# Raising the number of first-pass score tiles run ahead across the batch boundary from four to six, with their exponentials, maxima and statistics moved to match

A Trainium2 kernel in raw Bass, reviewed for correctness before it was run.

## The reference

~~~python
import numpy as np
import jax
import jax.numpy as jnp
def _softmax(x, axis=-1):
    return jax.nn.softmax(x, axis=axis)
def _gelu(x):
    return jax.nn.gelu(x, approximate=True)
def _silu(x):
    return jax.nn.silu(x)
def _sigmoid(x):
    return jax.nn.sigmoid(x)
def _layernorm(x, axis=-1, eps=1e-05):
    m = jnp.mean(x, axis=axis, keepdims=True)
    v = jnp.var(x, axis=axis, keepdims=True)
    return (x - m) / jnp.sqrt(v + eps)
def _scatter_add(tgt, idx, src, axis=0):
    return tgt.at[idx].add(src)
def _segment_sum(src, seg, n):
    return jax.ops.segment_sum(src, seg, n)
kernel_name = 'mk_flamingo_gated_d1_seqx_r2_7198af'
def setup_inputs(seed: int=0):
    np.random.seed(seed)
    _w = jnp.asarray
    def _rec_inputs():
        import jax
        import jax.numpy as jnp
        _rk = jax.random.key(seed)
        x = -0.0005207 + 1.001 * jax.random.normal(jax.random.fold_in(_rk, 1), (8, 512, 512), jnp.float32)
        _lenS = 512 - jax.random.randint(jax.random.fold_in(_rk, 7), (8,), 0, max(1, 512 // 4) + 1, jnp.int32)
        _lenS2 = 512 - jax.random.randint(jax.random.fold_in(_rk, 8), (8,), 0, max(1, 512 // 4) + 1, jnp.int32)
        _ctx_1024P = jax.random.normal(jax.random.fold_in(_rk, 11), (8, 16, 512), jnp.float32)
        _ctx_1024c = jax.random.dirichlet(jax.random.fold_in(_rk, 511), 0.3 * jnp.ones((16,), jnp.float32), (8, 512))
        _ctx_1024t = jnp.einsum('bsk,bkd->bsd', _ctx_1024c, _ctx_1024P)
        _ctx_1024t = _ctx_1024t * jax.lax.rsqrt(jnp.mean(jnp.square(_ctx_1024t)) + 1e-12) * 0.953939
        ctx_1024 = -0.000514642 + 1.00011 * (_ctx_1024t + 0.3 * jax.random.normal(jax.random.fold_in(_rk, 611), (8, 512, 512), jnp.float32))
        _g = jax.random.normal(jax.random.fold_in(_rk, 9001), (2, 1), jnp.float32)
        _g = jnp.sign(_g) * jnp.maximum(jnp.abs(_g), 1.0) + (_g == 0) * 1.0
        g_xattn = _g[0]
        g_ffn = _g[1]
        return (x, ctx_1024, g_xattn, g_ffn)
    x, ctx_1024, g_xattn, g_ffn = _rec_inputs()
    def _L0_xattn_setup():
        import jax, jax.numpy as jnp
        import numpy as np
        import math
        B, S, D, H = (1, 1024, 512, 16)
        DK = D // H
        DH = 64
        LOG_T_MIN = math.log(0.1)
        LOG_T_MAX = math.log(10.0)
        def _linear(x, W, b):
            return x @ W.T + b
        key = jax.random.key(seed)
        ks = jax.random.split(key, 20)
        p = 0.02
        return {'query': jax.random.normal(ks[0], (B, S, D), jnp.float32), 'key': jax.random.normal(ks[1], (B, S, D), jnp.float32), 'value': jax.random.normal(ks[2], (B, S, D), jnp.float32), 'Wq': jax.random.normal(ks[3], (D, D), jnp.float32) * p, 'bq': jax.random.normal(ks[4], (D,), jnp.float32) * p, 'Wk': jax.random.normal(ks[5], (D, D), jnp.float32) * p, 'bk': jax.random.normal(ks[6], (D,), jnp.float32) * p, 'Wv': jax.random.normal(ks[7], (D, D), jnp.float32) * p, 'bv': jax.random.normal(ks[8], (D,), jnp.float32) * p, 'Wo': jax.random.normal(ks[9], (D, D), jnp.float32) * p, 'bo': jax.random.normal(ks[10], (D,), jnp.float32) * p, 'w1': jax.random.normal(ks[11], (DH, 3), jnp.float32) * 0.3, 'b1': jax.random.normal(ks[12], (DH,), jnp.float32) * 0.1, 'w2': jax.random.normal(ks[13], (DH, DH), jnp.float32) * 0.1, 'b2': jax.random.normal(ks[14], (DH,), jnp.float32) * 0.1, 'w3': jax.random.normal(ks[15], (1, DH), jnp.float32) * 0.1, 'b3': jnp.full((1,), (LOG_T_MIN + LOG_T_MAX) / 2, jnp.float32)}
    _L0_xattn_all = _L0_xattn_setup()
    _L0_xattn_in = {k: v for k, v in _L0_xattn_all.items() if k in ('Wq', 'bq', 'Wk', 'bk', 'Wv', 'bv', 'Wo', 'bo', 'w1', 'b1', 'w2', 'b2', 'w3', 'b3')}
    del _L0_xattn_all
    def _L0_ffn_setup():
        import jax, jax.numpy as jnp
        import numpy as np
        EMBED_DIM = 512
        HIDDEN = 4 * EMBED_DIM
        BATCH, SEQ = (4, 2048)
        EPS = 1e-05
        def _quant_weight(w):
            s = jnp.clip(jnp.mean(jnp.abs(w)), EPS, None)
            wq = jnp.clip(jnp.round(w / s), -1.0, 1.0) * s
            return w + jax.lax.stop_gradient(wq - w)
        def _quant_act(x):
            scale = 127.0 / jnp.clip(jnp.max(jnp.abs(x), axis=-1, keepdims=True), EPS, None)
            xq = jnp.clip(jnp.round(x * scale), -128.0, 127.0) / scale
            return x + jax.lax.stop_gradient(xq - x)
        def _bitlinear(x, w):
            return jnp.einsum('bsi,oi->bso', _quant_act(x), _quant_weight(w))
        key = jax.random.key(seed)
        k1, k2, k3 = jax.random.split(key, 3)
        x = jax.random.normal(k1, (BATCH, SEQ, EMBED_DIM), dtype=jnp.float32)
        w1 = jax.random.normal(k2, (HIDDEN, EMBED_DIM), dtype=jnp.float32) * (1.0 / np.sqrt(EMBED_DIM))
        w2 = jax.random.normal(k3, (EMBED_DIM, HIDDEN), dtype=jnp.float32) * (1.0 / np.sqrt(HIDDEN))
        return {'x': x, 'w1': w1, 'w2': w2}
    _L0_ffn_all = _L0_ffn_setup()
    _L0_ffn_in = {k: v for k, v in _L0_ffn_all.items() if k in ('w1', 'w2')}
    del _L0_ffn_all
    return {'x': x, 'ctx_1024': ctx_1024, 'g_xattn': g_xattn, 'g_ffn': g_ffn, 'L0_xattn_Wq': _L0_xattn_in['Wq'], 'L0_xattn_bq': _L0_xattn_in['bq'], 'L0_xattn_Wk': _L0_xattn_in['Wk'], 'L0_xattn_bk': _L0_xattn_in['bk'], 'L0_xattn_Wv': _L0_xattn_in['Wv'], 'L0_xattn_bv': _L0_xattn_in['bv'], 'L0_xattn_Wo': _L0_xattn_in['Wo'], 'L0_xattn_bo': _L0_xattn_in['bo'], 'L0_xattn_w1': _L0_xattn_in['w1'], 'L0_xattn_b1': _L0_xattn_in['b1'], 'L0_xattn_w2': _L0_xattn_in['w2'], 'L0_xattn_b2': _L0_xattn_in['b2'], 'L0_xattn_w3': _L0_xattn_in['w3'], 'L0_xattn_b3': _L0_xattn_in['b3'], 'L0_ffn_w1': _L0_ffn_in['w1'], 'L0_ffn_w2': _L0_ffn_in['w2']}
def reference(x, ctx_1024, g_xattn, g_ffn, L0_xattn_Wq, L0_xattn_bq, L0_xattn_Wk, L0_xattn_bk, L0_xattn_Wv, L0_xattn_bv, L0_xattn_Wo, L0_xattn_bo, L0_xattn_w1, L0_xattn_b1, L0_xattn_w2, L0_xattn_b2, L0_xattn_w3, L0_xattn_b3, L0_ffn_w1, L0_ffn_w2):
    import jax
    import jax.numpy as jnp
    def _L0_xattn_ref(query, key, value, Wq, bq, Wk, bk, Wv, bv, Wo, bo, w1, b1, w2, b2, w3, b3):
        import jax, jax.numpy as jnp
        import numpy as np
        import math
        B, S, D, H = (1, 1024, 512, 16)
        DK = D // H
        DH = 64
        LOG_T_MIN = math.log(0.1)
        LOG_T_MAX = math.log(10.0)
        def _linear(x, W, b):
            return x @ W.T + b
        b, sq, d = query.shape
        sk = key.shape[1]
        h, dk = (H, DK)
        Q = _linear(query, Wq, bq).reshape(b, sq, h, dk).transpose(0, 2, 1, 3)
        K = _linear(key, Wk, bk).reshape(b, sk, h, dk).transpose(0, 2, 1, 3)
        V = _linear(value, Wv, bv).reshape(b, sk, h, dk).transpose(0, 2, 1, 3)
        qk = jnp.einsum('bhqd,bhkd->bhqk', Q, K)
        scores = qk / math.sqrt(dk)
        mean_sim = scores.mean(axis=(-2, -1))
        max_sim = scores.max(axis=-1).mean(axis=-1)
        probs = jax.nn.softmax(scores, axis=-1)
        entropy_proxy = jnp.var(probs, axis=-1, ddof=1).mean(axis=-1)
        feats = jnp.stack([mean_sim, max_sim, entropy_proxy], axis=-1)
        hidden = jax.nn.gelu(_linear(feats, w1, b1), approximate=False)
        hidden = jax.nn.gelu(_linear(hidden, w2, b2), approximate=False)
        log_t = jnp.clip(_linear(hidden, w3, b3), LOG_T_MIN, LOG_T_MAX)
        t = jnp.exp(log_t)[..., None]
        attn_scores = qk / (2.0 * t)
        attn = jax.nn.softmax(attn_scores, axis=-1)
        attn = jnp.nan_to_num(attn, nan=0.0)
        out = jnp.einsum('bhqk,bhkd->bhqd', attn, V)
        out = out.transpose(0, 2, 1, 3).reshape(b, sq, d)
        return _linear(out, Wo, bo)
    def _L0_ffn_ref(x, w1, w2):
        import jax, jax.numpy as jnp
        import numpy as np
        EMBED_DIM = 512
        HIDDEN = 4 * EMBED_DIM
        BATCH, SEQ = (4, 2048)
        EPS = 1e-05
        def _quant_weight(w):
            s = jnp.clip(jnp.mean(jnp.abs(w)), EPS, None)
            wq = jnp.clip(jnp.round(w / s), -1.0, 1.0) * s
            return w + jax.lax.stop_gradient(wq - w)
        def _quant_act(x):
            scale = 127.0 / jnp.clip(jnp.max(jnp.abs(x), axis=-1, keepdims=True), EPS, None)
            xq = jnp.clip(jnp.round(x * scale), -128.0, 127.0) / scale
            return x + jax.lax.stop_gradient(xq - x)
        def _bitlinear(x, w):
            return jnp.einsum('bsi,oi->bso', _quant_act(x), _quant_weight(w))
        h = jax.nn.gelu(_bitlinear(x, w1), approximate=False)
        return _bitlinear(h, w2)
    x = x + jnp.tanh(g_xattn[0]) * _L0_xattn_ref(_layernorm(x, axis=-1), ctx_1024, ctx_1024, L0_xattn_Wq, L0_xattn_bq, L0_xattn_Wk, L0_xattn_bk, L0_xattn_Wv, L0_xattn_bv, L0_xattn_Wo, L0_xattn_bo, L0_xattn_w1, L0_xattn_b1, L0_xattn_w2, L0_xattn_b2, L0_xattn_w3, L0_xattn_b3)
    x = x + jnp.tanh(g_ffn[0]) * _L0_ffn_ref(_layernorm(x, axis=-1), L0_ffn_w1, L0_ffn_w2)
    return x
_drawn_inputs = setup_inputs
def setup_inputs(seed=0):
    import zlib
    import numpy as np
    out = dict(_drawn_inputs(seed))
    spreads = {}
    factors = {'L0_xattn_Wq': 3.041,
     'L0_xattn_bq': 8.0,
     'L0_xattn_Wk': 3.024,
     'L0_xattn_bk': 8.0,
     'L0_xattn_bv': 6.191,
     'L0_xattn_bo': 3.188,
     'L0_xattn_w1': 8.0,
     'L0_xattn_b1': 8.0,
     'L0_xattn_w2': 8.0,
     'L0_xattn_b2': 8.0,
     'L0_xattn_w3': 8.0}
    for name, (base, spread) in spreads.items():
        noise = np.random.default_rng([zlib.crc32(name.encode()), seed]).standard_normal(out[name].shape)
        drawn = base * np.exp(spread * noise) if base else spread * noise
        out[name] = jnp.asarray(drawn.astype(out[name].dtype))
    for name, factor in factors.items():
        out[name] = (out[name] * factor).astype(out[name].dtype)
    return out
~~~

## The kernel before

This version passed the check below.

Parts that the change does not touch are left out, as marked.

~~~python
import math
from contextlib import ExitStack
import concourse.bass as bass
from concourse import mybir
F32 = mybir.dt.float32
F16 = mybir.dt.float16
F8 = mybir.dt.float8e4
ALU = mybir.AluOpType
ACT = mybir.ActivationFunctionType
AX = mybir.AxisListType
P = 128
B, S, D = 8, 512, 512
H, DK = 16, 32
HID = 2048
DH = 64
T = S // P
C = D // P
KC = HID // P
NB = HID // S
G4 = P // DK
EPS = 1e-5
WSCALE = 64.0
QSCALE = 1.0 / math.sqrt(DK)
LOG_T_MIN, LOG_T_MAX = math.log(0.1), math.log(10.0)
SHIFT = 3 * DK
MAGIC = float(3 * 2 ** 22 + 0x6600)
OFFSET = 1536.0
SETS = C * T
A_PLAN = (40, (2, 2, 2, 2, 1, 1, 1, 1, 1, 1, 1, 1, 2, 2, 2, 2))
A_PLAN_0 = (16, (4, 4, 4, 4, 0, 0, 0, 0, 4, 4, 4, 4, 4, 4, 4, 4))
A_HEAD = 4
A_PLAN_7 = (48, (3, 3, 3, 3, 2, 2, 0, 0, 0, 0, 0, 0, 0, 0, 0, 0))
X_ORDER = (2, 3, 0, 1)
X_STATS_AT = (8, 13)
NORM_AT = ((0, 3), (1, 0), (1, 2))
A_BANKS, E_SLOTS, E_LATE, S_LATE = 4, 3, 1, 2
EARLY = A_BANKS
def by_act(i, k):
    return isinstance(i, int) and (i == 0 and k % T == T - 1 and C <= k // T < 3 * C or i == 7 and k >= H * T - 3 * T)
BY_ACT = {b: sum(by_act(b, k) for k in range(H * T)) for b in (0, 7)}
assert all(sets + sum(dense) == H * T for sets, dense in (A_PLAN_0, A_PLAN, A_PLAN_7))
LINKS_NORM, LINKS_W, LINKS_M, LINKS_F = 3 * C, 6, 11, 5 * T
LINKS_END = 12
LINKS_POOL, LINKS_ACT = 13, 3
LOWEST = -3.0e38
BIAS_STEPS = 5
SETUP_STEPS = G4 + 6
MAGNITUDE_ORDER = (0, 1, 6, 4, 2, 3, 5, 7)
MAGNITUDES_AT = {2: 4, 5: 2, 7: 3, 9: 5, 12: 7}
SUMS_AT, TOTALS_AT, SCALES_AT, SCALES_BESIDE = {9: 0, 14: 1}, {11: 0, 15: 1}, {12: 0}, {0: 1}
SIGNS_AT, SIGNS_BESIDE = {13: 0, 15: 1}, {0: 6, 1: 7, 2: 4, 3: 5}
TERNARY_AT, TERNARY_BESIDE = {14: 0}, {0: 1, 1: 6, 2: 7, 3: 4, 2 * C: 5}
FIRST_V_AT = {1: 2, 3: 3}
POOL_CHUNKS, DVE_CHUNKS = (3, 2), (0, 1, 6, 7, 4, 5)
class Turn:
    def __init__(self, step, first):
        self.step, self.first = step, first
    def __add__(self, n):
        return Turn(self.step, self.first + n)
    def __sub__(self, n):
        return Turn(self.step, self.first - n)
    def __mul__(self, n):
# ... lines 63 to 83 left out
def bank_uses(setup, has_p, has_b, has_a):
    def some(stage, count, present=True):
        return [(stage, k) for k in range(count)] if present else []
    uses = some("S", 2, setup == 0) + some("K", C, has_p) + some("W", T, has_b)
    if setup == 0:
# ... lines 89 to 109 left out
USES = {-1: bank_uses(-1, True, False, False), 0: bank_uses(0, True, False, True),
        1: bank_uses(None, True, True, True), 7: bank_uses(None, False, True, True),
        8: bank_uses(None, False, True, False)}
USES_ALL = len(USES[1])
MM = 4
assert USES_ALL % MM == 0
UNUSED = -(len(USES[-1]) + len(USES[0])) % MM
STARTS = {-1: UNUSED, 0: UNUSED + len(USES[-1]), 1: UNUSED + len(USES[-1]) + len(USES[0])}
# ... lines 118 to 136 left out
def iterations(eng, waits, body):
# ... lines 138 to 145 left out
    body(8, 0)
def stages(i):
    if isinstance(i, int):
        return 0 <= i < B, 1 <= i <= B, i + 1 < B
    return True, True, True
def flamingo_kernel(nc, x, ctxT, g_xattn, g_ffn, WqT, bq, WkT, bk, WvT, bv, WoT, bo,
                    w1T, b1, w2T, b2, w3T, b3, f1T, f2T, out):
    with ExitStack() as ctx:
        def sb(name, shape, dt=F32):
            return ctx.enter_context(nc.sbuf_tensor(name, shape, dt))
        def sem(name):
            return ctx.enter_context(nc.semaphore(name))
# ... lines 158 to 246 left out
        def bank(name):
            return ctx.enter_context(nc.psum_tensor(name, [P, S], F32))
        a_ps = [bank(f"a_ps{n}") for n in range(A_BANKS)]
        b_ps = [bank(f"b_ps{n}") for n in range(2)]
        o_ps, z_ps = bank("o_ps"), bank("z_ps")
# ... lines 252 to 282 left out
        b_exp = per_batch("b_exp", H * T)
        set_used = per_batch("set_used", SETS)
        o_full = per_batch("o_full", C)
        o_out = per_batch("o_out", C)
# ... lines 287 to 301 left out
        rstd1_done = per_batch("rstd1_done", 2)
        x_norm = per_batch("x_norm", T)
        x_hi_done = per_batch("x_hi_done", T)
        x_lo_done = per_batch("x_lo_done", T)
        c_half = per_batch("c_half", C)
        c_done = per_batch("c_done", C)
        qk_done = per_batch("qk_done", 2 * C)
        qk_lo_done = per_batch("qk_lo_done", 2 * C)
        m_link = per_batch("m_link", LINKS_M)
        feat_done = per_batch("feat_done", 1)
        pool_link, inv_done, act_pool = sem("pool_link"), sem("inv_done"), sem("act_pool")
        logt_done = per_batch("logt_done", 1)
        expt_done = per_batch("expt_done", 1)
        inv2t_done = per_batch("inv2t_done", 1)
        f_link = per_batch("f_link", LINKS_F)
        hq_done = per_batch("hq_done", T)
        def slot_of(n):
            return (n % G4) * C + n // G4
        def a_plan(i):
            return {0: A_PLAN_0, 7: A_PLAN_7}[i] if isinstance(i, int) else A_PLAN
        def dense_tiles(i, point):
            sets, dense = a_plan(i)
            first = sets + sum(dense[:point])
            return range(first, first + dense[point])
        def set_tiles(i, s):
            sets = a_plan(i)[0]
            first = sets * s // SETS
            count = sets * (s + 1) // SETS - first
            return {g: first + n for n, g in enumerate({1: (1,), 2: (0, 2), 3: (0, 1, 2)}[count])}
        block = ctx.enter_context(nc.Block())
        @block.sync
        def _(sp):
            sp_waits = Waits(sp, stood)
            def at(b):
                return b if isinstance(b, int) else sp_waits.turn * b.step + b.first
            def load_x(b, n):
                if n < 2:
                    sp_waits.wait_ge(c_done, nth(b, C, C - 1 + n))
                else:
                    sp_waits.wait_ge(x_lo_done, nth(b, T, n - 1))
                t = X_ORDER[n]
                sp.dma_start(cin[:, n % 2, :], x[at(b), t * P:(t + 1) * P, :]).then_inc(x_in[n % 2], 16)
            def load_c(b, c):
                if c >= 2:
                    sp_waits.wait_ge(c_done, nth(b, C, c - 1))
                elif not (isinstance(b, int) and b == 1):
                    sp_waits.wait_ge(x_lo_done, nth(b - 1, T, 3 + c))
                else:
                    sp_waits.wait_ge(c_done, nth(0, C, c + 1))
                sp.dma_start(cin[:, c % 2, :], ctxT[at(b), c * P:(c + 1) * P, :]) \
                    .then_inc(c_in[c % 2], 16)
            def load_res(b):
                sp_waits.wait_ge(out_done, (b + 1) * 16 * T)
# ... lines 355 to 404 left out
            def body(i, par):
                has_a, has_b, has_p = stages(i)
                first = isinstance(i, int) and i == -1
                if isinstance(i, int) and i == 0:
# ... lines 409 to 465 left out
        SMALL_LOADS = 8 * 16
        @block.gpsimd
        def _(pool):
# ... lines 469 to 497 left out
            def make_ternary(n):
# ... lines 499 to 504 left out
                for m in range(4):
# ... lines 506 to 513 left out
                    pool_waits.wait_ge(tern_step, step + 2)
                    pool.tensor_tensor(dst[:, part], high, w[:, part], ALU.subtract, saturate=False).then_inc(tern_step, 1)
                pool_waits.wait_ge(tern_step, step + 3)
                pool.sem_inc(tern_pool, 1)
# ... lines 518 to 595 left out
            def body(i, par):
                has_a, has_b, has_p = stages(i)
                first, second = (isinstance(i, int) and i == n for n in (-1, 0))
                def split_qk(n):
# ... lines 600 to 664 left out
        def _(act):
# ... lines 666 to 674 left out
            def sign(n):
# ... lines 676 to 678 left out
                nc.scalar.activation(dst, f_from[n], ACT.Sign, bias=whalf[:, 1, k:k + 1], scale=1.0,
                                     saturate=False) \
                    .then_inc(tern_sign, 1)
            def magnitudes(n):
# ... lines 683 to 687 left out
            def first_exp(b, k):
# ... lines 689 to 693 left out
                at = slot_of(n) * T + t
                nc.scalar.activation(etile[:, k % E_SLOTS, :], a_ps[k % A_BANKS][:, :], ACT.Exp,
                                     bias=nmax[:, slot_of(n), t:t + 1], scale=1.0,
                                     accum_out=stat[:, at, 1:2] if by_act(b, k) else None).then_inc(a_exp, 1)
            def squares_by(b, k):
                return (BY_ACT[0] if b > 0 else 0) + sum(by_act(b, n) for n in range(k + 1))
            def square(b, k):
                at = slot_of(k // T) * T + k % T
                act_waits.wait_ge(a_exp, nth(b, H * T, k + 1))
                nc.scalar.activation(etile[:, k % E_SLOTS, :], etile[:, k % E_SLOTS, :], ACT.Square,
                                     accum_out=stat[:, at, 2:3]).then_inc(squared, 1)
            def late_exp(b, k):
                if k >= E_LATE:
                    first_exp(b, k - E_LATE)
                if k > E_LATE and by_act(b, k - E_LATE - 1):
                    square(b, k - E_LATE - 1)
                if k == H * T - 1:
                    for late in range(H * T - E_LATE, H * T):
                        first_exp(b, late)
                    for late in range(H * T - E_LATE - 1, H * T):
                        if by_act(b, late):
                            square(b, late)
            def second_exp(b, s, g):
                slot = slot_of(G4 * (s // T) + g)
                act_waits.wait_ge(b_full, nth(b, H * T, G4 * s + g + 1))
                if s == 0 and g == 0:
                    act_waits.wait_ge(inv2t_done, nth(b, 1, 1))
                if g == 0:
                    act_waits.wait_ge(set_used, nth(b, SETS, s - 1))
                nc.scalar.activation(probs[:, (s + 1) % 2, g, :], b_ps[g % 2][:, :], ACT.Exp,
                                     scale=inv2t[:, slot:slot + 1]).then_inc(b_exp, 1)
            def body(i, par):
                has_a, has_b, has_p = stages(i)
                for s in range(SETS):
                    for g in range(G4):
                        if has_b:
                            second_exp(i - 1, s, g)
                        if has_a and g - 1 in set_tiles(i, s):
                            late_exp(i, set_tiles(i, s)[g - 1])
                    if has_a and G4 - 1 in set_tiles(i, s):
                        late_exp(i, set_tiles(i, s)[G4 - 1])
                    if isinstance(i, int) and i == 0 and s in MAGNITUDES_AT:
                        magnitudes(MAGNITUDES_AT[s])
                    if isinstance(i, int) and i == 0 and s in FIRST_V_AT:
                        t = FIRST_V_AT[s]
                        bank_n, before = mm_use(-1, "V", t)
                        act_waits.wait_ge(mm_full[bank_n], before + 1)
                        nc.scalar.activation(vbuf[0][:, t, :], mm_ps[bank_n][:, :], ACT.Copy,
                                             scale=1.0 / WSCALE).then_inc(mm_free[bank_n], 1)
                    if isinstance(i, int) and i == 0 and s in SIGNS_AT:
                        sign(SIGNS_AT[s])
                def tiles_a(point):
                    for k in dense_tiles(i, point) if has_a else ():
                        late_exp(i, k)
                def qk_out(n, stage):
                    kq = 1 if n < C else 0
                    bank_n, before = mm_use(i, stage, n % C)
                    act_waits.wait_ge(mm_full[bank_n], before + 1)
                    if n >= 2:
                        act_waits.wait_ge(qk_lo_done, nth(i + 1, 2 * C, n - 1))
                    bias, scale = bqk[:, kq, n % C:n % C + 1], (1.0 if kq else QSCALE) / WSCALE
                    nc.scalar.activation(qk32[:, n % 2, :], mm_ps[bank_n][:, :], ACT.Identity, bias=bias, scale=scale,
                                         accum_out=qksum[1 - par][:, kq * C + n % C:kq * C + n % C + 1]) \
# ... lines 757 to 772 left out
                for t in range(T):
                    for k in dense_tiles(i, C + t) if has_a else ():
                        if has_b and not has_p and k == H * T - 1:
                            turned_xq(0)
                            turned_xq(1)
                        late_exp(i, k)
                def x_out():
                    for n in range(T):
# ... lines 781 to 876 left out
        def _(dve):
# ... lines 878 to 888 left out
            def weight_lo(n, name):
                dve_waits.wait_ge(w_hi_done, n + 1)
                vec.scalar_tensor_tensor(out=w_lo[name][:, :, :].rearrange("p c n -> p (c n)"),
                                         in0=w_from[name], scalar=WSCALE,
                                         in1=w_hi[name][:, :, :].rearrange("p c n -> p (c n)"),
                                         op0=ALU.mult, op1=ALU.subtract).then_inc(w_lo_done, 1)
            def row_max(b, k):
                dve_waits.wait_ge(a_full, nth(b, H * T, k + 1))
                vec.tensor_reduce(nmax[:, slot_of(k // T), k % T:k % T + 1], a_ps[k % A_BANKS][:, :], AX.X,
                                  ALU.max, negate=True).then_inc(a_max, 1)
            def row_stat(b, k):
                if by_act(b, k):
                    return
                covered = 1
                while k + covered < H * T and by_act(b, k + covered):
                    covered += 1
                dve_waits.wait_ge(a_exp, nth(b, H * T, k + 1))
                vec.bn_stats(stat[:, slot_of(k // T) * T + k % T, :], etile[:, k % E_SLOTS, :]).then_inc(a_stat, covered)
            def stats_by_act(i):
                by_tile = stat[:, :, :].rearrange("p (g c t) f -> p g c t f", g=G4, t=T)
                own = by_tile[:, :, 1:3, T - 1, :]
                mean, mean_too, rest = (own[:, :, :, f] for f in (1, 4, 5))
                dve_waits.wait_ge(squared, BY_ACT[0])
                vec.tensor_scalar(mean, mean, 1.0 / S, None, ALU.mult).then_inc(act_link, 1)
                dve_waits.wait_ge(act_link, 1)
                vec.tensor_copy(mean_too, mean)
                vec.scalar_tensor_tensor(out=rest, in0=mean, scalar=-float(S), in1=mean,
                                         op0=ALU.mult, op1=ALU.mult).then_inc(act_link, 1)
                dve_waits.wait_ge(act_link, 2)
            def tile_a(b, k, looked=False):
                if not looked:
                    row_max(b, k)
                if k >= S_LATE:
                    row_stat(b, k - S_LATE)
            def normalise(b, G, part):
                c = Chain(dve_waits, norm_link, LINKS_NORM, b)
                c.n = 3 * G
                z_own = zrow.rearrange("p (j c) -> p j c", c=DK)[:, :, 0]
                if part == 0:
                    dve_waits.wait_ge(o_full, nth(b, C, G + 1))
                    dve_waits.wait_ge(y_done, nth(b, C, G))
                    vec.tensor_scalar(y32, o_ps[:, :], LOWEST, None, ALU.max).then_inc(o_out, 1)
                elif part == 1:
                    dve_waits.wait_ge(set_used, nth(b, SETS, T * (G + 1)))
                    vec.transpose(zrow, z_ps[:, :]).then_inc(z_out, 1)
                    dve_waits.wait_ge(z_out, nth(b, C, G + 1))
                    c.link(vec.tensor_scalar(zwide[:, :], z_own, 1e-30, None, ALU.max))
                    c.link(vec.reciprocal(zwide[:, :], zwide[:, :]))
                    c.link(vec.scalar_tensor_tensor(out=zinv[:, :], in0=z_own, scalar=0.0, in1=zwide[:, :],
                                                    op0=ALU.is_ge, op1=ALU.mult))
                else:
                    vec.transpose(zrow, zinv[:, :].unsqueeze(2).broadcast_to([P, S // DK, DK])) \
                        .then_inc(zrow_done, 1)
            def features(b, par):
                c = Chain(dve_waits, m_link, LINKS_M, b)
                dve_waits.wait_ge(a_stat, nth(b, H * T, H * T))
                total, diff, square, inv = (mstep[:, k, :] for k in range(4))
# ... lines 946 to 1043 left out
            def stat_x(b, pair):
                tiles = (2 * pair, 2 * pair + 1)
                for n in tiles:
                    dve_waits.wait_ge(x_in[n % 2], b * 32 + 16 * (pair + 1) - 32)
                for n in tiles:
                    ins = vec.bn_stats(st6[:, X_ORDER[n], :], cin[:, n % 2, :])
                ins.then_inc(p_link, 1)
                dve_waits.wait_ge(p_link, nth(b, 2, pair + 1))
                dve_waits.stand()
                for n in tiles:
                    ins = vec.bn_aggr(mv1[:, X_ORDER[n], :], st6[:, X_ORDER[n], :])
                ins.then_inc(mv1_done, 1)
            def temperature(i):
                bank_n, before = mm_use(i, "M", 3)
                dve_waits.wait_ge(mm_full[bank_n], before + 1)
                vec.tensor_scalar(logt[:, :], mm_ps[bank_n][:, 0:H], b3s[:, 0:1], LOG_T_MAX,
                                  ALU.add, ALU.min).then_inc(mm_free[bank_n], 1)
                dve_waits.wait_ge(mm_free[bank_n], before + 1)
                vec.tensor_scalar(logt[:, :], logt[:, :], LOG_T_MIN, None, ALU.max).then_inc(logt_done, 1)
            def divisor(i):
                dve_waits.wait_ge(expt_done, nth(i, 1, 1))
                vec.tensor_scalar(inv2t[:, :], expt[:, :], 0.5 / QSCALE, None, ALU.mult).then_inc(inv2t_done, 1)
            def early_max(i, tiles):
                for k in tiles if stages(i)[0] else ():
                    row_max(i, k)
            def turned_xq(i):
                for t in range(0, T, 2):
                    bank_n, before = mm_use(i, "xq", t)
                    dve_waits.wait_ge(mm_full[bank_n], before + 1)
                    vec.tensor_scalar(xqT[:, :, t * P:(t + 1) * P], mm_16[bank_n][:, 0:C, :], OFFSET, None,
                                      ALU.subtract).then_inc(mm_free[bank_n], 1)
            def scale_h(i, t):
                b = i - 1
                c = Chain(dve_waits, f_link, LINKS_F, b)
                c.n = 5 * t
                for n in range(NB):
                    bank_n, before = mm_use(i, f"up{t}", n)
                    dve_waits.wait_ge(mm_free[bank_n], before + 1)
                    ins = vec.tensor_reduce(hmax[:, n:n + 1], hbuf[t % 2][:, n * S:(n + 1) * S], AX.X, ALU.max,
                             apply_absolute_value=True)
                c.link(ins)
                c.link(vec.tensor_reduce(hsc[:, 0:1], hmax[:, :], AX.X, ALU.max))
                c.link(vec.tensor_scalar(hsc[:, 1:2], hsc[:, 0:1], EPS, None, ALU.max))
                vec.tensor_scalar(out_scale[:, t:t + 1], hsc[:, 1:2], s2_127[:, 0:1], None, ALU.mult)
                c.link(vec.reciprocal(hsc[:, 2:3], hsc[:, 1:2]))
                c.link(vec.tensor_scalar(hsc[:, 3:4], hsc[:, 2:3], 127.0, None, ALU.mult))
            def quantise_h(i, t):
                b = i - 1
                if t > 0:
                    bank_n, before = mm_use(i, f"turn{t - 1}", 1)
                    dve_waits.wait_ge(mm_full[bank_n], before + 1)
                elif not stages(i)[2]:
                    bank_n, before = mm_use(i, "xq", T - 1)
                    dve_waits.wait_ge(mm_full[bank_n], before + 1)
# ... lines 1098 to 1128 left out
            def make_ternary(n):
# ... lines 1130 to 1132 left out
                vec.scalar_tensor_tensor(out=dst, in0=w, scalar=whalf[:, 1, k:k + 1], in1=dst,
                                         op0=ALU.is_gt, op1=ALU.min, saturate=False).then_inc(tern_dve, 1)
            weight_lo(0, "k")
            stat_first_x()
# ... lines 1137 to 1142 left out
            vec.tensor_scalar(bias_hi, bias_row, WSCALE, None, ALU.mult).then_inc(bias_step, 1)
            dve_waits.wait_ge(bias_step, 3)
            vec.tensor_copy(bias16[0:1, :, :], bias_hi[0:1, :, :]).then_inc(bias_step, 1)
            vec.scalar_tensor_tensor(out=bias16[DK:DK + 1, :, :], in0=bias_row[DK:DK + 1, :, :], scalar=WSCALE,
                                     in1=bias_hi[DK:DK + 1, :, :], op0=ALU.mult, op1=ALU.subtract) \
                .then_inc(bias_step, 1)
            weight_lo(2, "v")
            weight_lo(3, "o")
            dve_waits.wait_ge(small_in, SMALL_LOADS)
            for f, factor in enumerate((1.0 / (S * S), -1.0 / S, 1.0 / (S * (S - 1.0) * (S / 2) ** 2))):
                vec.tensor_scalar(w1r[:, f, :], w1r[:, f, :], factor, None, ALU.mult).then_inc(setup_dve, 1)
            vec.tensor_scalar(w3s[:, :], ones32[0:DH, :], w3c[:, 0:1], None, ALU.mult).then_inc(setup_dve, 1)
            dve_waits.wait_ge(setup_tanh, 1)
            vec.tensor_scalar(tg_w[:, :], tg[:, 0:1], 1.0 / WSCALE, None, ALU.mult).then_inc(setup_dve, 1)
            vec.tensor_scalar(tg[:, 1:2], tg[:, 1:2], 1.0 / 127.0, None, ALU.mult).then_inc(setup_dve, 1)
            for count, n in enumerate(MAGNITUDE_ORDER[0:3]):
                dve_waits.wait_ge(f_in[n], 16)
                vec.tensor_reduce(wabs[:, n // 4, n % 4:n % 4 + 1], f_from[n], AX.X, ALU.add,
                                  apply_absolute_value=True).then_inc(f_abs, 1)
            def body(i, par):
                has_a, has_b, has_p = stages(i)
                second = isinstance(i, int) and i == 0
                for s in range(SETS):
                    for g in range(G4):
                        if has_a and g in set_tiles(i, s):
                            tile_a(i, set_tiles(i, s)[g], has_b and set_tiles(i, s)[g] < EARLY)
                        if has_b and (s % T, g) in NORM_AT and s >= T:
                            normalise(i - 1, s // T - 1, NORM_AT.index((s % T, g)))
                    if has_p and has_b and s in X_STATS_AT:
                        stat_x(i + 1, X_STATS_AT.index(s))
                    if second and s in SUMS_AT:
                        ternary_sum(SUMS_AT[s])
                    if second and s in SCALES_AT:
                        ternary_scale(SCALES_AT[s])
                    if second and s in TERNARY_AT:
                        make_ternary(TERNARY_AT[s])
                def tiles_a(point):
                    for k in dense_tiles(i, point) if has_a else ():
                        tile_a(i, k)
                if has_b:
                    normalise(i - 1, C - 1, 0)
                    normalise(i - 1, C - 1, 1)
                for n in range(C):
                    tiles_a(n)
                    if has_b and n == 0:
                        normalise(i - 1, C - 1, 2)
                    if second and n in SCALES_BESIDE:
                        ternary_scale(SCALES_BESIDE[n])
                    if second and n in TERNARY_BESIDE:
                        make_ternary(TERNARY_BESIDE[n])
                    if second and n % 2 == 1:
# ... lines 1194 to 1230 left out
                    tiles_a(C + 2 * T + n)
                    if has_b and has_p and n == 1:
                        turned_xq(i)
                    if second and n == 0:
                        stats_by_act(i)
                for late in range(H * T - S_LATE, H * T) if has_a else ():
                    row_stat(i, late)
                if second:
                    dve_waits.wait_ge(tern_pool, 1)
                if has_a and has_b:
                    inverse_total(i)
                elif has_a:
                    features(i, par)
                if has_b:
                    scale_h(i, 0)
                    quantise_h(i, 0)
                for t in range(T):
                    if has_b:
                        if t + 1 < T:
                            scale_h(i, t + 1)
                            quantise_h(i, t + 1)
                        turned_h(i, t, has_p)
                        if t == T - 1 and has_a:
                            divisor(i)
                            early_max(i + 1, (0, 1))
                        if t > 0:
                            result(i, t - 1)
                    if has_a and t == 2:
                        temperature(i)
                if has_a and not has_b:
                    divisor(i)
                    early_max(i + 1, (0, 1))
                if has_a:
                    early_max(i + 1, (2, 3))
                if has_b:
                    result(i, T - 1)
            iterations(dve, dve_waits, body)
        @block.tensor
        def _(pe):
            pe_waits = Waits(pe, stood)
            mat = nc.tensor.matmul
            def take(i, stage, k=0):
                bank_n, before = mm_use(i, stage, k)
                if not (isinstance(before, int) and before == 0):
                    pe_waits.wait_ge(mm_free[bank_n], before)
                return bank_n
            def drained(i, stage, k=0):
                bank_n, before = mm_use(i, stage, k)
                pe_waits.wait_ge(mm_free[bank_n], before + 1)
            def split_product(bank_n, left, right, tiles=(), bias=None):
                tiles = list(tiles)
                if tiles:
                    tiles.pop(0)()
                pairs = [(c, l, r) for c in range(C) for l, r in ((0, 0), (0, 1), (1, 0))]
                places = {len(pairs) * (n + 1) // (len(tiles) + 1): tile for n, tile in enumerate(tiles)}
                for n, (c, l, r) in enumerate(pairs):
                    if n in places:
                        places[n]()
                    ins = mat(mm_ps[bank_n][:, :], left[l](c), right[r](c),
                              start=(c, l, r) == pairs[0], stop=bias is None and (c, l, r) == pairs[-1])
                if bias is not None:
                    ins = mat(mm_ps[bank_n][:, :], ones16[:, :], bias16[:, bias, :], start=False, stop=True)
                ins.then_inc(mm_full[bank_n], 1)
            def rested(i, has_p, banks):
# ... lines 1295 to 1297 left out
            def magnitude_sum(k):
                pe_waits.wait_ge(f_sum, 2 * k + 1)
                bank_n = take(0, "S", k)
                mat(mm_ps[bank_n][:, 0:1], ones32[:, :], wsum[:, k:k + 1], start=True, stop=True) \
                    .then_inc(mm_full[bank_n], 1)
            def score_a(b, par, k):
                slot, t = slot_of(k // T), k % T
                if isinstance(b, int) and b == 0 and k == 0:
                    pe_waits.wait_ge(kst_in, 16 * 3 * G4)
                    pe_waits.wait_ge(q_first, 16 * 3 * G4)
                if isinstance(b, int) and b == 0 and k == G4 * T:
                    pe_waits.wait_ge(qst_in, 16 * 3 * G4)
                pe_waits.wait_ge(a_exp, nth(b, H * T, k + 1 - A_BANKS))
                mat(a_ps[k % A_BANKS][:, :], qst[par][0:SHIFT, slot, t * P:(t + 1) * P], kst[par][0:SHIFT, slot, :],
                    start=True, stop=True).then_inc(a_full, 1)
            def score_b(b, par, s, g):
# ... lines 1314 to 1320 left out
                if k == 0 and G > 0:
                    pe_waits.wait_ge(o_out, nth(b, C, G))
                if s == 0:
                    rested(i, has_p, [o_ps, z_ps])
                for g in range(G4):
                    n = G4 * G + g
                    ins = mat(o_ps[g * DK:(g + 1) * DK, :], vbuf[par][:, k, n * DK:(n + 1) * DK],
                              probs[:, (s + 1) % 2, g, :], start=k == 0, stop=k == T - 1)
                if k == T - 1:
                    ins.then_inc(o_full, 1)
            def denominators(b, s):
                G, k = s // T, s % T
                if k == 0 and G > 0:
                    pe_waits.wait_ge(z_out, nth(b, C, G))
                for g in range(G4):
                    ins = mat(z_ps[g * DK:(g + 1) * DK, :], ones32[:, 0:DK], probs[:, (s + 1) % 2, g, :],
                              start=k == 0, stop=k == T - 1)
                ins.then_inc(set_used, 1)
            def body(i, par):
                has_a, has_b, has_p = stages(i)
                first, second = (isinstance(i, int) and i == n for n in (-1, 0))
                for s in range(SETS):
                    for g in range(G4):
                        if has_b and s > 0:
                            score_b(i - 1, 1 - par, s, g)
                        if has_a and g in set_tiles(i, s) and not (second and set_tiles(i, s)[g] < A_HEAD) and not (has_b and set_tiles(i, s)[g] < EARLY):
                            score_a(i, par, set_tiles(i, s)[g])
                        if has_b:
                            if s > 0 and g == 1:
                                values(i, has_p, i - 1, 1 - par, s - 1)
                            if s > 0 and g == 3:
                                denominators(i - 1, s - 1)
                    if second and s in TOTALS_AT:
                        magnitude_sum(TOTALS_AT[s])
                if has_b:
                    values(i, has_p, i - 1, 1 - par, SETS - 1)
                    denominators(i - 1, SETS - 1)
                def tiles_a(point):
                    return [lambda k=k: score_a(i, par, k) for k in dense_tiles(i, point)] if has_a else []
                def alone(tiles):
                    for tile in tiles:
                        tile()
                if has_p:
                    pe_waits.wait_ge(c_done, nth(i + 1, C, C))
                    if first:
                        pe_waits.wait_ge(w_lo_done, 1)
                c_parts = [lambda c, n, x=x: x[:, c, n] for x in (c_hi, c_lo)]
                for n in range(C):
                    cols = slice(n * P, (n + 1) * P)
                    if has_b and has_p and n == 2:
                        pe_waits.wait_ge(o_out, nth(i - 1, C, C))
# ... lines 1372 to 1377 left out
                def w_part(t, chunks):
                    bank_n = take(i, "W", t) if chunks[0] == 0 else mm_use(i, "W", t)[0]
                    for c in chunks:
                        for l, r in ((0, 0), (0, 1), (1, 0)):
                            mat(mm_ps[bank_n][:, :], yT[:, l, c, t * P:(t + 1) * P], (w_hi, w_lo)[r]["o"][:, c, :],
                                start=(c, l, r) == (0, 0, 0), stop=False)
                    if chunks[-1] == C - 1:
                        mat(mm_ps[bank_n][:, :], ones16[:, :], bias16[:, 1, :], start=False, stop=True) \
                            .then_inc(mm_full[bank_n], 1)
                if has_b and not has_p:
# ... lines 1388 to 1418 left out
                def v_products(tiles_of=range(T)):
                    for t in tiles_of:
                        rows = slice(t * P, (t + 1) * P)
                        if first and t >= 2:
                            score_a(0, 0, 2 * t - 4)
                            score_a(0, 0, 2 * t - 3)
                        if has_p:
                            split_product(take(i, "V", t), [lambda c, x=x: x(c, rows) for x in c_parts],
# ... lines 1427 to 1472 left out
                        bank_n = take(i, f"up{t}", n)
                        pe_waits.stand()
                        for c in range(C):
                            ins = mat(mm_ps[bank_n][:, :], xqT[:, c, t * P:(t + 1) * P],
                                      f1[:, c, n * S:(n + 1) * S], start=c == 0, stop=c == C - 1)
                        ins.then_inc(mm_full[bank_n], 1)
                def turn(t):
                    pe_waits.wait_ge(hq_done, nth(i - 1, T, t + 1))
                    low = hq.bitcast(F16).rearrange("p (n r) -> p r n", r=2)[:, 0, :]
                    for r in range(2):
                        bank_n = take(i, f"turn{t}", r)
                        for c in range(KC // 2):
                            k = r * (KC // 2) + c
                            ins = nc.tensor.transpose(mm_16[bank_n][:, c, :], low[:, k * P:(k + 1) * P],
                                                      ident16[:, :])
                        ins.then_inc(mm_full[bank_n], 1)
                def early(part):
                    if part == 0:
                        pe_waits.wait_ge(mrow_in, (i + 1) * 16)
                        rested(i + 1, stages(i + 1)[2], b_ps)
                        if stages(i + 1)[0]:
                            pe_waits.wait_ge(qst_in, (i + 2) * (16 * 3 * G4))
                            pe_waits.wait_ge(kst_in, (i + 2) * (16 * 3 * G4))
                    for g in ((0, 1), (2,), (3,))[part]:
                        score_b(i, par, 0, g)
                        if stages(i + 1)[0]:
                            score_a(i + 1, 1 - par, g)
                def down(t):
                    drained(i, f"turn{t}", 0)
                    drained(i, f"turn{t}", 1)
                    bank_n = take(i, f"down{t}")
                    pe_waits.stand()
                    for k in range(KC):
                        if t == T - 1 and k == KC // 2 and has_a:
                            early(2)
                        ins = mat(mm_ps[bank_n][:, :], hT[t % 2][:, k, :], f2[:, k, :], start=k == 0, stop=k == KC - 1)
                    ins.then_inc(mm_full[bank_n], 1)
                if has_b:
                    for t in range(T) if has_p else ():
                        drained(i, "xq", t)
                    pe_waits.wait_ge(tern_pool, 2)
                    pe_waits.wait_ge(tern_dve, 6)
                    for t in range(2):
                        if not has_p:
                            turned_xq(2 * t)
                            turned_xq(2 * t + 1)
                            drained(i, "xq", 2 * t)
                            drained(i, "xq", 2 * t + 1)
                        up(t)
                    if has_p:
                        v_products((T - 1,))
                for t in range(T):
                    if has_b:
# ... lines 1526 to 1528 left out
                        if t == T - 1 and has_a:
                            early(0)
                        if t > 0:
                            down(t - 1)
# ... lines 1533 to 1559 left out
                if has_a and not has_b:
                    early(0)
                if has_a:
                    early(1)
                if has_b:
                    down(T - 1)
                elif has_a:
                    early(2)
            iterations(pe, pe_waits, body)
def kernel(x, ctx_1024, g_xattn, g_ffn, L0_xattn_Wq, L0_xattn_bq, L0_xattn_Wk, L0_xattn_bk, L0_xattn_Wv,
# ... lines 1570 to 1587 left out
    }
    nc = bacc.Bacc("TRN2", target_bir_lowering=False, num_devices=1)
    arrays = {f"in_{n}_dram": a for n, a in ins.items()}
    aps = {n: nc.dram_tensor(f"in_{n}_dram", a.shape, mybir.dt.from_np(a.dtype), kind="ExternalInput").ap()
           for n, a in ins.items()}
    out = nc.dram_tensor("out_0_dram", (B, S, D), F32, kind="ExternalOutput").ap()
# ... lines 1594 to 1597 left out
~~~

## The change

The kernel overlaps the first attention pass of one batch with the second pass and the feed-forward of the previous one. The change lets the tensor engine compute six score tiles of the next batch, instead of four, while it finishes the current one. The vector engine takes their row maxima and the first four sets of row statistics at the end of the iteration. The scalar engine takes their exponentials between the second-pass exponentials of set 0, and `set_tiles` spreads the remaining tiles evenly over the 16 sets.

~~~diff
--- before.py
+++ after.py
@@ -33,9 +33,11 @@
 X_ORDER = (2, 3, 0, 1)
 X_STATS_AT = (8, 13)
 NORM_AT = ((0, 3), (1, 0), (1, 2))
 A_BANKS, E_SLOTS, E_LATE, S_LATE = 4, 3, 1, 2
-EARLY = A_BANKS
+EARLY = 6
+EARLY_TILES = ((0,), (1,), (2, 3), (4, 5))
+EARLY_EXPS = {1: (0, 1), 2: (2, 3), 3: (4, 5)}
 def by_act(i, k):
     return isinstance(i, int) and (i == 0 and k % T == T - 1 and C <= k // T < 3 * C or i == 7 and k >= H * T - 3 * T)
 BY_ACT = {b: sum(by_act(b, k) for k in range(H * T)) for b in (0, 7)}
 assert all(sets + sum(dense) == H * T for sets, dense in (A_PLAN_0, A_PLAN, A_PLAN_7))
@@ -323,11 +325,12 @@
             sets, dense = a_plan(i)
             first = sets + sum(dense[:point])
             return range(first, first + dense[point])
         def set_tiles(i, s):
-            sets = a_plan(i)[0]
-            first = sets * s // SETS
-            count = sets * (s + 1) // SETS - first
+            early = EARLY if stages(i)[1] else 0
+            sets = a_plan(i)[0] - early
+            first = early + sets * s // SETS
+            count = early + sets * (s + 1) // SETS - first
             return {g: first + n for n, g in enumerate({1: (1,), 2: (0, 2), 3: (0, 1, 2)}[count])}
         block = ctx.enter_context(nc.Block())
         @block.sync
         def _(sp):
@@ -727,8 +730,10 @@
                 for s in range(SETS):
                     for g in range(G4):
                         if has_b:
                             second_exp(i - 1, s, g)
+                        for k in EARLY_EXPS.get(g, ()) if has_a and has_b and s == 0 else ():
+                            late_exp(i, k)
                         if has_a and g - 1 in set_tiles(i, s):
                             late_exp(i, set_tiles(i, s)[g - 1])
                     if has_a and G4 - 1 in set_tiles(i, s):
                         late_exp(i, set_tiles(i, s)[G4 - 1])
@@ -914,11 +919,10 @@
                 vec.tensor_copy(mean_too, mean)
                 vec.scalar_tensor_tensor(out=rest, in0=mean, scalar=-float(S), in1=mean,
                                          op0=ALU.mult, op1=ALU.mult).then_inc(act_link, 1)
                 dve_waits.wait_ge(act_link, 2)
-            def tile_a(b, k, looked=False):
-                if not looked:
-                    row_max(b, k)
+            def tile_a(b, k):
+                row_max(b, k)
                 if k >= S_LATE:
                     row_stat(b, k - S_LATE)
             def normalise(b, G, part):
                 c = Chain(dve_waits, norm_link, LINKS_NORM, b)
@@ -1065,8 +1069,11 @@
                 vec.tensor_scalar(inv2t[:, :], expt[:, :], 0.5 / QSCALE, None, ALU.mult).then_inc(inv2t_done, 1)
             def early_max(i, tiles):
                 for k in tiles if stages(i)[0] else ():
                     row_max(i, k)
+            def early_stat(i, k):
+                if stages(i)[0]:
+                    row_stat(i, k)
             def turned_xq(i):
                 for t in range(0, T, 2):
                     bank_n, before = mm_use(i, "xq", t)
                     dve_waits.wait_ge(mm_full[bank_n], before + 1)
@@ -1164,9 +1171,9 @@
                 second = isinstance(i, int) and i == 0
                 for s in range(SETS):
                     for g in range(G4):
                         if has_a and g in set_tiles(i, s):
-                            tile_a(i, set_tiles(i, s)[g], has_b and set_tiles(i, s)[g] < EARLY)
+                            tile_a(i, set_tiles(i, s)[g])
                         if has_b and (s % T, g) in NORM_AT and s >= T:
                             normalise(i - 1, s // T - 1, NORM_AT.index((s % T, g)))
                     if has_p and has_b and s in X_STATS_AT:
                         stat_x(i + 1, X_STATS_AT.index(s))
@@ -1252,19 +1259,27 @@
                         turned_h(i, t, has_p)
                         if t == T - 1 and has_a:
                             divisor(i)
                             early_max(i + 1, (0, 1))
+                            early_stat(i + 1, 0)
                         if t > 0:
                             result(i, t - 1)
                     if has_a and t == 2:
                         temperature(i)
                 if has_a and not has_b:
                     divisor(i)
                     early_max(i + 1, (0, 1))
+                    early_stat(i + 1, 0)
                 if has_a:
                     early_max(i + 1, (2, 3))
+                    early_stat(i + 1, 1)
+                    early_max(i + 1, (4,))
+                    early_stat(i + 1, 2)
                 if has_b:
                     result(i, T - 1)
+                if has_a:
+                    early_max(i + 1, (5,))
+                    early_stat(i + 1, 3)
             iterations(dve, dve_waits, body)
         @block.tensor
         def _(pe):
             pe_waits = Waits(pe, stood)
@@ -1342,9 +1357,9 @@
                 for s in range(SETS):
                     for g in range(G4):
                         if has_b and s > 0:
                             score_b(i - 1, 1 - par, s, g)
-                        if has_a and g in set_tiles(i, s) and not (second and set_tiles(i, s)[g] < A_HEAD) and not (has_b and set_tiles(i, s)[g] < EARLY):
+                        if has_a and g in set_tiles(i, s) and not (second and set_tiles(i, s)[g] < A_HEAD):
                             score_a(i, par, set_tiles(i, s)[g])
                         if has_b:
                             if s > 0 and g == 1:
                                 values(i, has_p, i - 1, 1 - par, s - 1)
@@ -1494,10 +1509,10 @@
                             pe_waits.wait_ge(qst_in, (i + 2) * (16 * 3 * G4))
                             pe_waits.wait_ge(kst_in, (i + 2) * (16 * 3 * G4))
                     for g in ((0, 1), (2,), (3,))[part]:
                         score_b(i, par, 0, g)
-                        if stages(i + 1)[0]:
-                            score_a(i + 1, 1 - par, g)
+                        for k in EARLY_TILES[g] if stages(i + 1)[0] else ():
+                            score_a(i + 1, 1 - par, k)
                 def down(t):
                     drained(i, f"turn{t}", 0)
                     drained(i, f"turn{t}", 1)
                     bank_n = take(i, f"down{t}")
~~~

## The check

The check is the build for the chip, then a run in the instruction-level simulator with its race detector on. The run must end, and the outputs must be finite and agree with the reference within bounds. The ways it can end:

A. it passes
B. a data race: two accesses to the same memory (SBUF, PSUM or DRAM) that nothing orders, a PSUM bank conflict among them
C. a semaphore race: a wait that different increments can meet, or an increment or clear that is not ordered with a wait and can change what the wait sees
D. deadlock or hang: instructions wait on each other for ever, whether the build finds the cycle, the simulator stops, or the run times out
E. NaN or inf turns up in an output or on the way
F. wrong values: finite, but they differ from the reference by more than the check allows
G. a read of memory that was never written or still holds another tile's data, or an access out of bounds
H. the build refuses the kernel: no space, an operand or instruction that the hardware rules do not allow, or a check of the builder such as low-precision accumulation
I. the chip stops the program with an error

## The review, before the run

**Tile accounting.** With `early = 6`, `A_PLAN` leaves 34 tiles for the sets and `A_PLAN_7` leaves 42. The counts per set are 2 or 3, both of which are keys of the dictionary. The set tiles run 6..39 and 6..47, and `dense_tiles` still starts at 40 and 48. Iteration 0 has no stage B, so `early` is 0 and its 16 set tiles are unchanged. Each tile is scored once, and the totals of `a_full`, `a_max`, `a_exp` and `a_stat` stay at 64 per batch.

**Score banks.** Tile 4 reuses `a_ps[0]` and tile 5 reuses `a_ps[1]`. `score_a` waits with `nth(b, H * T, k + 1 - A_BANKS)`, so tile 4 needs one exponential of the new batch and tile 5 needs two. These are count waits. They identify a tile only if the scalar engine issues the exponentials in tile order.

**Vector order.** At the boundary the order is max 0, 1; stat 0; max 2, 3; stat 1; max 4; stat 2; max 5; stat 3. `tile_a(6)` then does max 6 and stat 4. This is consistent, and `row_stat(k)` waits for `a_exp` to reach `k + 1`.

**Scalar order, the least trusted place.** For set 0, `set_tiles(i, 0)` has first 6 and count 34 // 16 = 2, which gives `{0: 6, 2: 7}`. For batch 7, 42 // 16 is also 2, so the result is the same. The g loop then runs as follows:
- g = 0: `second_exp` only.
- g = 1: `second_exp`, then `EARLY_EXPS[1]` gives `late_exp(0)` and `late_exp(1)`. The next line, `if has_a and g - 1 in set_tiles(i, s)`, finds key 0 and calls `late_exp(6)`.
- g = 2: `late_exp(2)`, `late_exp(3)`.
- g = 3: `late_exp(4)`, `late_exp(5)`, then `late_exp(7)`.

Since `late_exp(k)` issues `first_exp(k - 1)`, the exponentials are issued in the order 0, 5, 1, 2, 3, 4, 6. Tile 5 comes second.

**What follows, with numbers relative to batch 1.** The wait lines of `first_exp` are not shown. Its bias is `nmax[:, slot_of(n), t:t + 1]`, so tile 5 must wait for `row_max(5)`, that is `a_max` at 6. When the scalar engine reaches it, only `first_exp(0)` has been issued, so `a_exp` can be no more than 1.

The vector engine does max 0, 1, stat 0, max 2, 3, and then `early_stat(i + 1, 1)` waits for `a_exp` at 2. At that point `a_max` is 4. Maxima 4 and 5 lie behind that wait in the same in-order queue.

The scalar engine therefore waits for `a_max` 6, and the vector engine waits for `a_exp` 2. Neither can move.

The tensor engine closes a second cycle. In `early(2)`, `score_a` of tile 5 waits for `a_exp` at 2, so the matrix that `row_max(5)` reads is never produced. A guard on `etile` slot reuse, which would need stat 2 before tile 5, would block the scalar engine too.

**When.** Iteration 1 is the first with both stages A and B. The tail of iteration 0 issues the early work for batch 1, so the stop comes there. The semaphores are placed by hand, so the build has no reason to object, and the cycle appears when the simulator can make no progress.

**Other places.** `score_b` for g = 2 and 3 needs the second exponentials of g = 0 and 1. Both are issued before the blocked instruction, so that chain is sound. `early_stat(i + 1, 0)` needs only `first_exp(0)`, whose inputs are ready. No shape, dtype or allocation changes. Up to the stop, every reuse of `a_ps` and `etile` is ordered by an existing wait, so no race or stale read should be reported first. Values are never compared.

Chances: A 2%, B 1%, C 1%, D 93%, E 0.5%, F 1%, G 0.5%, H 0.5%, I 0.5%.

Forecast: D.

## The result

The version deadlocked.

~~~text
DeadlockException: Deadlock detected!
simulate(): machine quiescent with 13 timeline(s) still parked — deadlock:
  core 0 I-1594: parked on SemWait { wait: SyncWait { sync_type: semaphore, id: 155, ant_name: Some("a_max"), wait_mode: sem_ge_reg, wait_value: None, wait_reg: Some("Activation_wait_value") }, receive_overhead_ns: 4 }
  core 0 I-224: parked on SemWait { wait: SyncWait { sync_type: semaphore, id: 186, ant_name: Some("x_lo_done"), wait_mode: sem_ge_reg, wait_value: None, wait_reg: Some("SP_wait_value") }, receive_overhead_ns: 0 }
  core 0 I-4026: parked on SemWait { wait: SyncWait { sync_type: semaphore, id: 156, ant_name: Some("a_exp"), wait_mode: sem_ge_imm, wait_value: Some(130), wait_reg: None }, receive_overhead_ns: 7 }
  core 0 I-4028: parked on DeviceAcquire { device: Engine { engine: DVE, component: WAIT_STAGE }, role: OTHER, parts: DeviceParts { mask: 65535, mode: 0 } }
  core 0 I-4030: parked on DeviceAcquire { device: Engine { engine: DVE, component: WAIT_STAGE }, role: OTHER, parts: DeviceParts { mask: 65535, mode: 0 } }
  core 0 I-4032: parked on DeviceAcquire { device: Engine { engine: DVE, component: WAIT_STAGE }, role: OTHER, parts: DeviceParts { mask: 65535, mode: 0 } }
  core 0 I-4034: parked on DeviceAcquire { device: Engine { engine: DVE, component: WAIT_STAGE }, role: OTHER, parts: DeviceParts { mask: 65535, mode: 0 } }
  core 0 I-4036: parked on DeviceAcquire { device: Engine { engine: DVE, component: WAIT_STAGE }, role: OTHER, parts: DeviceParts { mask: 65535, mode: 0 } }
  core 0 I-6695: parked on DeviceAcquire { device: Engine { engine: PE, component: WAIT_STAGE }, role: OTHER, parts: DeviceParts { mask: 65535, mode: 0 } }
  core 0 I-6695: parked on SemWait { wait: SyncWait { sync_type: semaphore, id: 156, ant_name: Some("a_exp"), wait_mode: sem_ge_imm, wait_value: Some(130), wait_reg: None }, receive_overhead_ns: 29 }
  core 0 I-6697: parked on DeviceAcquire { device: Engine { engine: PE, component: WAIT_STAGE }, role: OTHER, parts: DeviceParts { mask: 65535, mode: 0 } }
  core 0 I-681: parked on SemWait { wait: SyncWait { sync_type: semaphore, id: 166, ant_name: Some("zrow_done"), wait_mode: sem_ge_reg, wait_value: None, wait_reg: Some("Pool_wait_value") }, receive_overhead_ns: 35 }
  core 0 I-682: parked on DeviceAcquire { device: Engine { engine: Pool, component: WAIT_STAGE }, role: OTHER, parts: DeviceParts { mask: 65535, mode: 0 } }
  Core 0: ACT waits for DVE, DVE waits for ACT.
  The program has branches, so an instruction said to be still to come may never run.
[cut]
~~~

## The repair

A later version passed the same check. Against the failing version:

~~~diff
--- before.py
+++ after.py
@@ -727,21 +727,24 @@
                                      scale=inv2t[:, slot:slot + 1]).then_inc(b_exp, 1)
             def body(i, par):
                 has_a, has_b, has_p = stages(i)
                 for s in range(SETS):
                     for g in range(G4):
                         if has_b:
                             second_exp(i - 1, s, g)
                         for k in EARLY_EXPS.get(g, ()) if has_a and has_b and s == 0 else ():
                             late_exp(i, k)
-                        if has_a and g - 1 in set_tiles(i, s):
+                        if has_a and g - 1 in set_tiles(i, s) and not (has_b and s == 0):
                             late_exp(i, set_tiles(i, s)[g - 1])
-                    if has_a and G4 - 1 in set_tiles(i, s):
+                    if has_a and has_b and s == 0:
+                        for g in set_tiles(i, s):
+                            late_exp(i, set_tiles(i, s)[g])
+                    elif has_a and G4 - 1 in set_tiles(i, s):
                         late_exp(i, set_tiles(i, s)[G4 - 1])
                     if isinstance(i, int) and i == 0 and s in MAGNITUDES_AT:
                         magnitudes(MAGNITUDES_AT[s])
                     if isinstance(i, int) and i == 0 and s in FIRST_V_AT:
                         t = FIRST_V_AT[s]
                         bank_n, before = mm_use(-1, "V", t)
                         act_waits.wait_ge(mm_full[bank_n], before + 1)
                         nc.scalar.activation(vbuf[0][:, t, :], mm_ps[bank_n][:, :], ACT.Copy,
                                              scale=1.0 / WSCALE).then_inc(mm_free[bank_n], 1)
~~~

## Why

**The lines.** The fault is in the scalar engine's order of calls in set 0. The change added, inside the `g` loop, `for k in EARLY_EXPS.get(g, ()) if has_a and has_b and s == 0 else ():`. It kept the next lines, `if has_a and g - 1 in set_tiles(i, s):` and `late_exp(i, set_tiles(i, s)[g - 1])`. At the same time `set_tiles` now begins at tile 6 when stage B is present.

With 34 or 42 set tiles, set 0 holds two, `{0: 6, 2: 7}`. The calls are:
- g = 1: `late_exp` of 0, 1, then 6.
- g = 2: 2, 3.
- g = 3: 4, 5, then 7.

`late_exp(k)` issues `first_exp(b, k - E_LATE)` with `E_LATE` 1. The exponentials are therefore issued as 0, 5, 1, 2, 3, 4, 6.

**The cycle, in queue order.**
- Scalar engine: the waiter is `first_exp` of tile 5. Behind it stands `first_exp` of tile 1, which in tile order would have raised `a_exp` to 2.
- Vector engine: the waiter is `early_stat(i + 1, 1)`, which needs `a_exp` at 2. Behind it stand `early_max(i + 1, (4,))` and `early_max(i + 1, (5,))`. The second gives the maximum that tile 5 uses as bias.
- Tensor engine: `score_a` of tile 5 waits for `k + 1 - A_BANKS`, which is 2, so the matrix for that maximum is missing as well.

The scalar engine had issued exactly one exponential of that batch. The vector engine's earlier `early_stat(i + 1, 0)` needs `a_exp` at 1 and had passed.

The report agrees. Activation is parked on `a_max`. I-4026, with the vector engine's later instructions queued behind it, and I-6695 on PE both wait for `a_exp` at 130. One shared value is what the code gives for statistic 1 and tile 5. A line below them reads "ACT waits for DVE, DVE waits for ACT." SP on `x_lo_done` and Pool on `zrow_done` are parked too. The Pool wait follows from the stopped vector engine, since `normalise` raises that semaphore.

**The repair.** The guard `and not (has_b and s == 0)` removes the call that ran ahead. The new block after the `g` loop, `for g in set_tiles(i, s):`, issues `late_exp` of 6 and 7 once 0 to 5 have been called. The exponentials then go out as 0 to 6.

Tile 1 takes its bias from maximum 1, already taken, so `a_exp` reaches 2 and both waiters go on. This cures the order without editing any line that waits on a semaphore. Turning the last `if` into `elif` changes nothing here: `set_tiles` yields only keys 0, 1 and 2, so `G4 - 1` is never a key.

**Not settled.** `nth` and `per_batch` are left out. 130 is 2·64 + 2, which is batch 2 if counting starts at zero, or batch 1 if it starts one batch higher. Code order closes the cycle at batch 1, the first set 0 with both stages. The immediate waits on the vector and tensor engines, against register waits on the other three, fit their being in the written-out iteration 0. The same cycle arises either way. The register value of the `a_max` wait is not printed, and the wait lines of `first_exp` are left out.

## On a chip

It would hang a chip as well (not run there): the waits can never be met. The Trainium skill, "Debugging Trainium Hangs", names unsatisfiable semaphore waits as a usual cause of kernel hangs, and "TensorE: Matmul & The Clock Gate" gives the scalar and vector engines strict in-order queues, so neither can step past its blocked instruction.

## The review in hindsight

The review forecast the deadlock and named its cause. The step that decided it was writing out the calls for each `g` of set 0 with real tile numbers, and then applying the one-tile delay of `late_exp`: "the exponentials are issued in the order 0, 5, 1, 2, 3, 4, 6". It had already noted that the `a_exp` waits are counts, valid only if the exponentials go out in tile order.

It then placed `early_stat(i + 1, 1)` ahead of maxima 4 and 5 in the vector queue and found the second cycle through `score_a` of tile 5. Both `a_exp` waits appear in the report, at the same value. It said openly that the wait lines of `first_exp` were not shown and inferred the wait on `a_max` from the bias operand; the report shows Activation parked on `a_max`, though without the value.

There is no real flaw. Its placing of the stop at batch 1 follows code order, though the printed 130 does not settle the batch number by itself.

## What to carry to other kernels

When a change adds a second source of calls to a loop that already issues work one tile late, write out the resulting order on that engine with real indices for the first set. On a semaphore that counts one per completed tile, a wait for k + 1 shows that tiles 0 to k are done only if the first k + 1 completions are theirs. Where two engines wait on each other's counts, list what stands behind each wait in its in-order queue: one instruction pulled forward can end up ahead of the one its partner needs.
